# A change to a kernel

A Trainium2 kernel in Tile. Each change is traced through the code before it is run; then its result is given, and at the end why.

## The inputs

From the reference program:

~~~python
kernel_name = 'mk_gnn_resnorm_d2_gnn_r8_4a3870'
~~~

The reference program's inputs, by name, type and shape:

~~~text
x: float32 [12500, 64]
src: int32 [200000]
dst: int32 [200000]
edge_attr_32: float32 [200000, 32]
edge_type_8: int32 [200000]
L0_gnn_u: float32 [16, 32]
L0_gnn_W1: float32 [192, 64]
L0_gnn_b1: float32 [64]
L0_gnn_W2: float32 [160, 64]
L0_gnn_b2: float32 [64]
L1_gnn_fc_weight: float32 [8, 64, 64]
L1_gnn_attn_weight: float32 [8, 128, 1]
~~~

## The kernel

This version passes the check below.

~~~python
from contextlib import ExitStack
import concourse.bass as bass
import concourse.tile as tile
from concourse import mybir
from concourse._compat import with_exitstack
from concourse.bass import ds
from concourse.masks import make_identity
F32 = mybir.dt.float32
BF16 = mybir.dt.bfloat16
I32 = mybir.dt.int32
AF = mybir.ActivationFunctionType
OP = mybir.AluOpType
AX = mybir.AxisListType
ENG = mybir.EngineType
PSUM = bass.MemoryType.PSUM
N, E, D, DE, NR = 12500, 200000, 64, 32, 8
P = 125
NT = N // P
KS = 4
RE = KS * P
S = 2
K = S * KS
NC = E // P
NRUN = E // RE
NG = NRUN // S
RQ = 4
W = 96
NWIN = (N + W - 1) // W
LATE = 1
NS = NG + LATE
NQ1 = 4
Q = 3 * NR + 1
C = D + 1
EPS = 1e-5
@with_exitstack
def gnn_kernel(ctx: ExitStack, tc, x, xT, src, dstp, dst, et, eaT, u, W1, b1, W2, b2, fc, aw, out):
    nc = tc.nc
    consts = ctx.enter_context(tc.tile_pool(name="consts", bufs=1))
    keep = ctx.enter_context(tc.tile_pool(name="keep", bufs=1))
    dram = ctx.enter_context(tc.tile_pool(name="dram", bufs=1, space=bass.MemoryType.DRAM))
    fixed = ctx.enter_context(tc.tile_pool(name="fixed", bufs=1, space=PSUM))
    a_tab = dram.tile([N + W, D], F32, name="a_tab")
    b_tab = dram.tile([N, D], F32, name="b_tab")
    z_tab = dram.tile([N * NR, D + 1], F32, name="z_tab")
    d_tab = dram.tile([N + W, Q], BF16, name="d_tab")
    x1_tab = dram.tile([N, D], F32, name="x1_tab")
    bases = dram.tile([3, NRUN], F32, name="bases")
    rel_tab = dram.tile([NRUN, RE], BF16, name="rel_tab")
    ident = consts.tile([128, 128], F32, name="ident")
    make_identity(nc, ident)
    none = consts.tile([P, 1], F32, name="none")
    nc.vector.memset(none, 0.0)
    eps = consts.tile([P, 1], F32, name="eps")
    nc.vector.memset(eps, EPS)
    iota = consts.tile([128, 128], F32, name="iota")
    nc.gpsimd.iota(iota, pattern=[[1, 128]], base=0, channel_multiplier=0,
                   allow_small_or_imprecise_dtypes=True)
    iota_p = consts.tile([128, 1], F32, name="iota_p")
    nc.gpsimd.iota(iota_p, pattern=[[0, 1]], base=0, channel_multiplier=1,
                   allow_small_or_imprecise_dtypes=True)
    minus_p = consts.tile([128, 1], F32, name="minus_p")
    nc.vector.tensor_scalar_mul(minus_p, iota_p, -1.0)
    steps = consts.tile([P, NWIN], F32, name="steps")
    nc.gpsimd.iota(steps, pattern=[[W, NWIN]], base=0, channel_multiplier=0,
                   allow_small_or_imprecise_dtypes=True)
    firsts = consts.tile([P, NT], F32, name="firsts")
    nc.gpsimd.iota(firsts, pattern=[[P, NT]], base=0, channel_multiplier=0,
                   allow_small_or_imprecise_dtypes=True)
    paces = consts.tile([1, NS], F32, name="paces")
    nc.gpsimd.iota(paces, pattern=[[P, NS]], base=0, channel_multiplier=0,
                   allow_small_or_imprecise_dtypes=True)
    ones_row = consts.tile([1, W], BF16, name="ones_row")
    nc.vector.memset(ones_row, 1.0)
    psc = fixed.tile([128, 512], F32, name="psc")
    nc.vector.tensor_copy(psc[:, :128], iota)
    iota_n, iota_r = psc[:P, :W], psc[:P, :NR]
    w1x = consts.tile([D, 2, D], F32, name="w1x")
    nc.sync.dma_start(w1x, W1[0:2 * D, :].rearrange("(s i) o -> i s o", s=2))
    w1u = consts.tile([DE, D], F32, name="w1u")
    nc.sync.dma_start(w1u, W1[2 * D + DE:, :])
    w2x = consts.tile([2 * D, D], F32, name="w2x")
    nc.sync.dma_start(w2x, W2[0:2 * D, :])
    w2u = consts.tile([DE, D], F32, name="w2u")
    nc.sync.dma_start(w2u, W2[2 * D:, :])
    u0 = consts.tile([DE, 1], F32, name="u0")
    nc.sync.dma_start(u0, u[0:1, :].rearrange("o c -> c o"))
    c1 = consts.tile([P, D], F32, name="c1")
    nc.sync.dma_start(c1, b1.partition_broadcast(P))
    c2 = consts.tile([P, D], F32, name="c2")
    nc.sync.dma_start(c2, b2.partition_broadcast(P))
    fcw = consts.tile([D, NR, D], F32, name="fcw")
    nc.scalar.dma_start(fcw, fc.rearrange("r i o -> i r o"))
    wsd = consts.tile([D, 2, NR], F32, name="wsd")
    src_i = keep.tile([P, NC], I32, name="src_i")
    nc.scalar.dma_start(src_i, src)
    et_i = keep.tile([P, NC], I32, name="et_i")
    nc.scalar.dma_start(et_i, et)
    dst_i = keep.tile([P, NC], I32, name="dst_i")
    nc.scalar.dma_start(dst_i, dstp)
    rel = keep.tile([P, NC], F32, name="rel")
    base_b = keep.tile([P, NRUN], F32, name="base_b")
    row_i = keep.tile([P, NC], I32, name="row_i")
    nc.vector.scalar_tensor_tensor(row_i, src_i, float(NR), et_i, OP.mult, OP.add)
    base_row = keep.tile([1, NRUN], I32, name="base_row")
    count_row = keep.tile([1, NRUN], I32, name="count_row")
    runs_more = keep.tile([1, 1], I32, name="runs_more")
    slot_row = keep.tile([1, NS + 1], I32, name="slot_row")
    dqs = []
    for j in range(2):
        t = keep.tile([P, Q], BF16, name=f"dq{j}")
        nc.vector.memset(t[:, 3 * NR:], 1.0)
        dqs.append(t)
    nodes = ctx.enter_context(ExitStack())
    npool = nodes.enter_context(tc.tile_pool(name="nodes", bufs=1))
    xa = npool.tile([2 * D, N + W], F32, name="xa")
    nc.gpsimd.memset(xa[D:, :], 0.0)
    for j in range(4):
        s = slice(j * (N // 4), (j + 1) * (N // 4))
        nc.sync.dma_start(xa[:D, s], xT[:, s])
    aws = []
    for j in range(4):
        t = npool.tile([128, S, D], F32, name=f"aw{j}")
        for s in range(S):
            nc.scalar.dma_start(t[W:, s, :], W1[2 * D:2 * D + DE, :])
        aws.append(t)
    with (
        tc.tile_pool(name="pre", bufs=1) as pre,
        tc.tile_pool(name="pre2", bufs=2) as pre2,
        tc.tile_pool(name="pre_ps", bufs=2, space=PSUM) as pps,
    ):
        for c, wu in ((c1, w1u), (c2, w2u)):
            ps = pps.tile([P, 4, 2 * D], F32, tag="ab", name="ps_c")
            nc.tensor.matmul(ps[:, 0, :D], u0.to_broadcast([DE, P]), wu, start=True, stop=True)
            nc.vector.tensor_add(c, c, ps[:, 0, :D])
        for j in range(NT // 4):
            ps = pps.tile([P, 4, 2 * D], F32, tag="ab", name="ps_ab")
            for i in range(4):
                t = j * 4 + i
                nc.tensor.matmul(ps[:, i, :], xa[:D, t * P:(t + 1) * P], w1x, start=True, stop=True)
            a_s = pre2.tile([P, 4, D], F32, name="a_s", bufs=4)
            b_s = pre2.tile([P, 4, D], F32, name="b_s", bufs=4)
            nc.scalar.copy(b_s, ps[:, :, D:])
            nc.vector.tensor_add(a_s, ps[:, :, :D], c1[:, None, :].to_broadcast([P, 4, D]))
            rows = slice(j * 4 * P, (j + 1) * 4 * P)
            nc.sync.dma_start(b_tab[rows, :].rearrange("(i p) d -> p i d", p=P), b_s)
            nc.scalar.dma_start(a_tab[rows, :].rearrange("(i p) d -> p i d", p=P), a_s)
        zero = pre.tile([W, D], F32, name="zero")
        nc.vector.memset(zero, 0.0)
        nc.scalar.dma_start(a_tab[N:, :], zero)
        zero_q = pre.tile([W, Q], BF16, name="zero_q")
        nc.vector.memset(zero_q, 0.0)
        nc.scalar.dma_start(d_tab[N:, :], zero_q)
        NQ = NRUN // RQ
        dg = pre.tile([NQ, RQ, RE], I32, name="dg")
        nc.sync.dma_start(dg, dst.rearrange("(q r) e -> q r e", r=RQ))
        low = pre.tile([NQ, RQ], F32, name="low")
        nc.vector.tensor_reduce(low, dg, AX.X, OP.min)
        nc.sync.dma_start(bases[0].rearrange("(q r) -> q r", r=RQ), low)
        dr = pre.tile([NQ, RQ, RE], BF16, name="dr")
        nc.vector.tensor_sub(dr, dg, low.unsqueeze(2).to_broadcast([NQ, RQ, RE]))
        nc.sync.dma_start(rel_tab.rearrange("(q r) e -> q r e", r=RQ), dr)
        high = pre.tile([NQ, RQ], F32, name="high")
        nc.vector.tensor_reduce(high, dg, AX.X, OP.max)
        nc.vector.tensor_sub(high, high, low)
        past = pre.tile([NQ, RQ, NWIN], F32, name="past")
        nc.vector.tensor_tensor(past, steps[:NQ, None, :].to_broadcast([NQ, RQ, NWIN]),
                                high.unsqueeze(2).to_broadcast([NQ, RQ, NWIN]), OP.is_le)
        count = pre.tile([NQ, RQ], F32, name="count")
        nc.vector.tensor_reduce(count, past, AX.X, OP.add)
        nc.sync.dma_start(bases[1].rearrange("(q r) -> q r", r=RQ), count)
        begun = pre.tile([NQ, RQ, NT], F32, name="begun")
        nc.vector.tensor_tensor(begun, firsts[:NQ, None, :].to_broadcast([NQ, RQ, NT]),
                                low.unsqueeze(2).to_broadcast([NQ, RQ, NT]), OP.is_le)
        at = pre.tile([NQ, RQ], F32, name="at")
        nc.vector.tensor_reduce(at, begun, AX.X, OP.add)
        nc.vector.tensor_scalar(at, at, -1.0, float(P), OP.add, OP.mult)
        nc.sync.dma_start(bases[2].rearrange("(q r) -> q r", r=RQ), at)
        both = pre.tile([1, 3, NRUN], F32, name="both")
        nc.sync.dma_start(both, bases.rearrange("(o s) r -> o s r", o=1))
        nc.vector.tensor_copy(base_row, both[:, 0, :])
        nc.vector.tensor_copy(count_row, both[:, 1, :])
        more = pre.tile([1, 1], F32, name="more")
        nc.vector.tensor_reduce(more, both[:, 1, :], AX.X, OP.max)
        one = pre.tile([1, 1], F32, name="one")
        nc.vector.tensor_scalar(one, more, 1.5, None, OP.is_lt)
        nc.vector.tensor_scalar(more, more, 1.5, float(NRUN), OP.is_ge, OP.mult)
        nc.vector.tensor_copy(runs_more, more)
        lo = [pre.tile([1, 2 * NS], F32, name=f"lo{i}") for i in range(2)]
        for t in lo:
            nc.vector.memset(t, float(N))
        nc.vector.tensor_reduce(lo[0][:, :NG - 1], both[:, 2, S:].rearrange("o (g s) -> o g s", s=S), AX.X, OP.min)
        step = 1
        while step < NS:
            nc.vector.tensor_tensor(lo[1][:, :NS], lo[0][:, :NS], lo[0][:, step:step + NS], OP.min)
            lo.reverse()
            step *= 2
        up = [pre.tile([1, 2 * NS], F32, name=f"up{i}") for i in range(2)]
        for t in up:
            nc.vector.memset(t, float(P))
        nc.vector.scalar_tensor_tensor(up[0][:, NS:], lo[0][:, :NS], one, paces, OP.mult, OP.subtract)
        step = 1
        while step < NS:
            nc.vector.tensor_tensor(up[1][:, NS:], up[0][:, NS:], up[0][:, NS - step:2 * NS - step], OP.min)
            up.reverse()
            step *= 2
        done = pre.tile([1, NS], F32, name="done")
        nc.vector.scalar_tensor_tensor(done, up[0][:, NS:], float(P), paces, OP.min, OP.add)
        nc.vector.tensor_copy(slot_row[:, NS:], done[:, NS - 1:])
        nc.vector.tensor_scalar(slot_row[:, :NS], done, -float(P), 0.0, OP.add, OP.max)
        nc.sync.dma_start(base_b, bases[0].partition_broadcast(P))
        nc.vector.tensor_sub(
            rel.rearrange("p (r k) -> p r k", k=KS), dst_i.rearrange("p (r k) -> p r k", k=KS),
            base_b.unsqueeze(2).to_broadcast([P, NRUN, KS]))
        for s in range(2):
            awb = pre2.tile([D, NR, D], F32, name="awb")
            nc.scalar.dma_start(awb, aw[:, s * D:(s + 1) * D].partition_broadcast(D))
            nc.vector.tensor_mul(awb, awb, fcw)
            nc.vector.tensor_reduce(wsd[:, s, :], awb, AX.X, OP.add)
    def window_of(row, at, *engines):
        return nc.values_load(row[0:1, at], engines=engines, min_val=0, max_val=N - 1,
                              skip_runtime_bounds_check_because="a destination, so a node")
    def each_window(body):
        last = nc.values_load(runs_more[0:1, 0:1], min_val=0, max_val=NRUN)
        with tc.For_i(0, last) as r:
            n = nc.values_load(count_row[0:1, ds(r, 1)], min_val=1, max_val=NWIN)
            with tc.For_i(1, n) as w:
                body(r, w)
    def spread(psum, row, n):
        ps = psum.tile([W, n, 512], F32, name="ps_row")
        for s in range(n):
            nc.tensor.matmul(ps[:, s, :RE], ones_row, row[:, s, :], start=True, stop=True)
        return ps[:, :, :RE]
    def choose(work, rel_of, n):
        oh = work.tile([P, n * KS, W], F32, name="oh")
        nc.vector.tensor_tensor(oh, iota_n[:, None, :].to_broadcast([P, n * KS, W]),
                                rel_of.unsqueeze(2).to_broadcast([P, n * KS, W]), OP.is_equal)
        return oh
    def further(work, r, w):
        chunks = ds(r * KS, KS)
        idx = work.tile([P, KS], I32, name="x_idx")
        nc.vector.tensor_copy(idx, src_i[:, chunks])
        rl = work.tile([P, KS], F32, name="x_rel")
        nc.vector.tensor_scalar(rl, dst_i[:, chunks], base_b[:, ds(r, 1)], None, OP.subtract)
        nc.vector.tensor_scalar(rl, rl, steps[:, ds(w, 1)], None, OP.subtract)
        row_i = work.tile([1, RE], I32, name="x_row_i")
        nc.sync.dma_start(row_i, dst[ds(r, 1), :])
        nc.vector.tensor_scalar(row_i, row_i, base_b[0:1, ds(r, 1)], None, OP.subtract)
        row = work.tile([1, 1, RE], BF16, name="x_row")
        nc.vector.tensor_scalar(row[:, 0, :], row_i, steps[0:1, ds(w, 1)], None, OP.subtract)
        base = nc.s_assert_within(
            window_of(base_row, ds(r, 1), ENG.DVE, ENG.SP) + w * W, 0, N - 1,
            skip_runtime_bounds_check_because="the window holds a destination of the run")
        return idx, rl, row, base
    def sum0(work, psum, n, idx, rel_of, row_of, ea_of, wins_of, aw_t):
        row = row_of()
        cb = work.tile([128, n, RE], F32, name="cb", bufs=4)
        nc.sync.dma_start(cb[W:, :, :], ea_of.rearrange("r c e -> c r e"))
        for s, b in enumerate(wins_of(ENG.SP)):
            nc.sync.dma_start(aw_t[:W, s, :], a_tab[ds(b, W), :])
        bg = work.tile([P, n * KS, D], F32, name="bg", bufs=4)
        for k in range(n * KS):
            nc.gpsimd.indirect_dma_start(
                out=bg[:, k, :], out_offset=None, in_=b_tab[:, :],
                in_offset=bass.IndirectOffsetOnAxis(ap=idx[:, k:k + 1], axis=0))
        yield
        ps_row = spread(psum, row, n)
        yield
        nc.vector.tensor_scalar(cb[:W, :, :], ps_row, iota_p[:W], None, OP.is_equal)
        yield
        pm = psum.tile([P, n * KS, D], F32, name="pm")
        for k in range(n * KS):
            s, i = divmod(k, KS)
            nc.tensor.matmul(pm[:, k, :], cb[:, s, i * P:(i + 1) * P], aw_t[:, s, :], start=True, stop=True)
        oh = choose(work, rel_of, n)
        yield
        msg = work.tile([P, n * KS, D], F32, name="msg")
        nc.vector.tensor_add(msg, pm, bg)
        nc.scalar.activation(msg, msg, AF.Relu)
        yield
        pa = psum.tile([128, n, W], F32, name="pa")
        for k in range(n * KS):
            s, i = divmod(k, KS)
            nc.tensor.matmul(pa[D:, s, :], msg[:, k, :], oh[:, k, :], start=(i == 0), stop=(i == KS - 1))
        yield
        wins = wins_of(ENG.DVE)
        yield
        for s, b in enumerate(wins):
            mine = xa[D:, ds(b, W)]
            nc.vector.tensor_add(mine, mine, pa[D:, s, :])
    def parts(work, v, to, shape):
        rest = work.tile(shape, F32, name="rest")
        nc.vector.tensor_copy(to(0), v)
        nc.vector.tensor_sub(rest, v, to(0))
        nc.vector.tensor_copy(to(1), rest)
        nc.vector.tensor_sub(to(2), rest, to(1))
    def finish0(work, psum, n0_of, dq):
        n0 = n0_of(ENG.DVE)
        yield
        xs = work.tile([2 * D, P], F32, name="xs")
        nc.vector.tensor_copy(xs, xa[:, ds(n0, P)])
        n0 = n0_of(ENG.SP)
        xn = work.tile([P, D], F32, name="xn")
        nc.sync.dma_start(xn, x[ds(n0, P), :])
        yield
        po = psum.tile([P, D], F32, name="po")
        nc.tensor.matmul(po, xs, w2x, start=True, stop=True)
        yield
        y = work.tile([P, D], F32, name="y")
        nc.vector.tensor_add(y, po, c2)
        nc.vector.scalar_tensor_tensor(y, y, 0.0, xn, OP.max, OP.add)
        st = work.tile([P, nc.vector.BN_STATS_DIM], F32, name="ln_st")
        nc.vector.bn_stats(out=st, in_=y)
        mv = work.tile([P, nc.vector.BN_AGGR_DIM], F32, name="ln_mv")
        nc.vector.bn_aggr(out=mv, in_=st)
        v = work.tile([P, 1], F32, name="ln_v1")
        nc.scalar.activation(v, mv[:, 1:2], AF.Sqrt, bias=eps)
        yield
        nc.vector.reciprocal(v, v)
        x1 = work.tile([P, D], F32, name="x1")
        nc.vector.tensor_scalar(x1, y, mv[:, 0:1], v, OP.subtract, OP.mult)
        nc.sync.dma_start(x1_tab[ds(n0, P), :], x1)
        yield
        px = psum.tile([D, P], F32, name="px")
        nc.tensor.transpose(px, x1, ident[:P, :P])
        yield
        x1T = work.tile([D, P], F32, name="x1T")
        nc.vector.tensor_copy(x1T, px)
        yield
        pz = psum.tile([P, NR, D], F32, name="pz")
        nc.tensor.matmul(pz, x1T, fcw, start=True, stop=True)
        yield
        pw = psum.tile([P, D], F32, name="pw")
        nc.tensor.matmul(pw[:, :2 * NR], x1T, wsd.rearrange("d s r -> d (s r)"), start=True, stop=True)
        yield
        z = work.tile([P, NR, D + 1], F32, name="z")
        nc.scalar.copy(z[:, :, :D], pz)
        nc.vector.tensor_copy(z[:, :, D], pw[:, :NR])
        nc.sync.dma_start(
            z_tab[ds(n0 * NR, P * NR), :].rearrange("(p r) c -> p (r c)", r=NR),
            z.rearrange("p r c -> p (r c)"))
        parts(work, pw[:, NR:2 * NR], lambda i: dq[:, i * NR:(i + 1) * NR], [P, NR])
        nc.sync.dma_start(d_tab[ds(n0, P), :], dq)
    def slot(i):
        return lambda engine: nc.values_load(
            slot_row[0:1, i:i + 1], engines=[engine], min_val=0, max_val=N - P,
            skip_runtime_bounds_check_because="the first node of a tile")
    def row_load(work, g):
        def load():
            row = work.tile([1, S, RE], BF16, name="row", bufs=4)
            nc.sync.dma_start(row, rel_tab[g * S:(g + 1) * S, :].rearrange("(o s) e -> o s e", o=1))
            return row
        return load
    def wins_load(g):
        return lambda engine: [window_of(base_row, slice(g * S + s, g * S + s + 1), engine) for s in range(S)]
    def all_of(pieces):
        for _ in pieces:
            pass
    class Banks:
        def __init__(self, pool, tags={}, **bufs):
            self.pool, self.tags, self.bufs = pool, tags, bufs
        def tile(self, shape, dt, name):
            return self.pool.tile(shape, dt, name=name, tag=self.tags.get(name, name), bufs=self.bufs.get(name, 1))
    groups, slots = {}, {}
    def group(g):
        if 0 <= g < NG:
            next(groups[g], None)
    def node(i):
        if 0 <= i < NS:
            next(slots[i], None)
    with (
        tc.tile_pool(name="l0", bufs=2) as work,
        tc.tile_pool(name="l0_ps", bufs=1, space=PSUM) as pool,
        tc.manual_schedule(),
    ):
        psum = Banks(pool, {"po": "small", "pw": "small"})
        for i in range(-3, NS + 2):
            g = i + 3
            if g < NG:
                c = slice(g * K, (g + 1) * K)
                groups[g] = sum0(work, psum, S, src_i[:, c], rel[:, c], row_load(work, g),
                                 eaT[g * S:(g + 1) * S], wins_load(g), aws[g % 4])
            if 0 <= i < NS:
                slots[i] = finish0(work, psum, slot(i), dqs[i % 2])
            group(i + 3)
            node(i - 2)
            group(i)
            node(i - 1)
            node(i - 2)
            group(i)
            group(i + 2)
            group(i)
            node(i)
            node(i - 1)
            node(i - 2)
            node(i - 1)
            group(i)
            node(i)
            node(i - 1)
            group(i + 3)
            group(i + 1)
            node(i)
    with (
        tc.tile_pool(name="r0", bufs=1) as work,
        tc.tile_pool(name="r0_ps", bufs=1, space=PSUM) as psum,
    ):
        def more0(r, w):
            idx, rl, row, base = further(work, r, w)
            all_of(sum0(work, psum, 1, idx, rl, lambda: row, eaT[ds(r, 1)], lambda engine: [base], aws[0]))
        each_window(more0)
    with (
        tc.tile_pool(name="r0n", bufs=1) as work,
        tc.tile_pool(name="r0n_ps", bufs=1, space=PSUM) as psum,
    ):
        begin = nc.values_load(slot_row[0:1, NS:], min_val=0, max_val=N)
        with tc.For_i(begin, N, P) as n0:
            at = nc.s_assert_within(n0, 0, N - P, skip_runtime_bounds_check_because="the first node of a tile")
            all_of(finish0(work, psum, lambda engine: at, dqs[0]))
    nodes.close()
    late = ctx.enter_context(tc.tile_pool(name="late", bufs=1))
    acc = late.tile([C, N + W], F32, name="acc")
    top = late.tile([C, N + W], F32, name="top")
    for t in (acc, top):
        nc.scalar.copy(t, none[:D + 1].to_broadcast([C, N + W]))
    def sum1(work, psum, n, idx, rel_of, et_of, row_of, wins_of):
        row = row_of()
        dw = work.tile([W, n, Q], BF16, name="dw", bufs=4)
        for s, b in enumerate(wins_of(ENG.SP)):
            nc.sync.dma_start(dw[:, s, :], d_tab[ds(b, W), :])
        zg = work.tile([P, n * KS, C], F32, name="zg", bufs=4)
        for k in range(n * KS):
            nc.gpsimd.indirect_dma_start(
                out=zg[:, k, :], out_offset=None, in_=z_tab[:, :],
                in_offset=bass.IndirectOffsetOnAxis(ap=idx[:, k:k + 1], axis=0))
        yield
        off = work.tile([W, n, RE], BF16, name="off")
        for s in range(n):
            ps_row = psum.tile([W, 512], F32, name="ps_row")
            nc.tensor.matmul(ps_row[:, :RE], ones_row, row[:, s, :], start=True, stop=True)
            nc.scalar.activation(off[:, s, :], ps_row[:, :RE], AF.Abs, bias=minus_p[:W])
            yield
        ohT = work.tile([W, n, RE], BF16, name="ohT", bufs=3)
        nc.scalar.activation(ohT, off, AF.Relu, bias=1.0, scale=-1.0)
        yield
        oh = choose(work, rel_of, n)
        yield
        pq = psum.tile([P, n * KS, Q + 4], F32, name="pq")
        for k in range(n * KS):
            s, i = divmod(k, KS)
            nc.tensor.matmul(pq[:, k, :Q], ohT[:, s, i * P:(i + 1) * P], dw[:, s, :], start=True, stop=True)
        yield
        er = work.tile([P, n * KS, NR], F32, name="er")
        nc.vector.tensor_tensor(er, iota_r[:, None, :].to_broadcast([P, n * KS, NR]),
                                et_of.unsqueeze(2).to_broadcast([P, n * KS, NR]), OP.is_equal)
        ed = work.tile([P, n * KS, 3, NR], F32, name="ed")
        nc.vector.tensor_tensor(ed, pq[:, :, :3 * NR].rearrange("p k (j r) -> p k j r", j=3),
                                er.unsqueeze(2).to_broadcast([P, n * KS, 3, NR]), OP.mult)
        e = work.tile([P, n * KS], F32, name="e")
        nc.vector.tensor_reduce(e, ed.rearrange("p k j r -> p k (j r)"), AX.X, OP.add)
        yield
        nc.vector.tensor_add(e, e, zg[:, :, D])
        nc.vector.scalar_tensor_tensor(e, e, 0.0, pq[:, :, 3 * NR], OP.max, OP.mult)
        pt = psum.tile([128, n * (W + P)], F32, name="pt")
        tp = pt[:P, :n * W].rearrange("p (s w) -> p s w", s=n)
        tt = pt[:W, n * W:].rearrange("p (s e) -> p s e", s=n)
        t = work.tile([P, n, W], F32, name="t")
        for i in range(KS):
            for s in range(n):
                k = s * KS + i
                to = t if i == KS - 1 else tp
                if i == 0:
                    nc.vector.tensor_scalar(to[:, s, :], oh[:, k, :], e[:, k:k + 1], None, OP.mult)
                else:
                    nc.vector.scalar_tensor_tensor(to[:, s, :], oh[:, k, :], e[:, k:k + 1], tp[:, s, :],
                                                   OP.mult, OP.max)
        for s in range(n):
            nc.tensor.transpose(tt[:, s, :], t[:, s, :], ident[:P, :P])
        yield
        m = work.tile([W, n], F32, name="m")
        nc.vector.tensor_reduce(m, tt, AX.X, OP.max)
        mq = work.tile([W, n, 3], BF16, name="mq")
        parts(work, m, lambda i: mq[:, :, i], [W, n])
        yield
        for k in range(n * KS):
            s, i = divmod(k, KS)
            nc.tensor.matmul(pq[:, k, Q:Q + 3], ohT[:, s, i * P:(i + 1) * P], mq[:, s, :], start=True, stop=True)
        yield
        em = work.tile([P, n * KS], F32, name="em")
        nc.vector.tensor_reduce(em, pq[:, :, Q:Q + 3], AX.X, OP.add)
        nc.vector.tensor_sub(e, e, em)
        wz = work.tile([P, n * KS, C], F32, name="wz")
        nc.scalar.activation(pq[:, :, Q + 3], e, AF.Exp)
        nc.scalar.activation(wz[:, :, D], e, AF.Exp)
        yield
        nc.vector.tensor_mul(wz[:, :, :D], zg[:, :, :D], pq[:, :, Q + 3:].to_broadcast([P, n * KS, D]))
        yield
        pb = psum.tile([C, n, 512], F32, name="pb")[:, :, :4 * W].rearrange("c s (j w) -> c s j w", j=4)
        ph = pb[:, :, 3, :]
        for s in range(n):
            nc.tensor.matmul(pb[:, s, 0, :], m[:, s:s + 1].to_broadcast([W, C]), ident[:W, :W],
                             start=True, stop=True)
        for k in range(n * KS):
            s, i = divmod(k, KS)
            nc.tensor.matmul(ph[:, s, :], wz[:, k, :], oh[:, k, :], start=(i == 0), stop=(i == KS - 1))
        yield
        wins = wins_of(ENG.DVE)
        yield
        d = work.tile([C, n, W], F32, name="d")
        for s, b in enumerate(wins):
            most = top[:, ds(b, W)]
            nc.vector.tensor_sub(d[:, s, :], most, pb[:, s, 0, :])
            nc.vector.tensor_max(most, most, pb[:, s, 0, :])
        r = work.tile([C, 2, n, W], F32, name="r")
        fe = work.tile([C, n, W], F32, name="fe")
        nc.scalar.activation(r[:, 0, :, :], d, AF.Relu)
        nc.scalar.activation(fe, r[:, 0, :, :], AF.Exp, scale=-1.0)
        nc.scalar.activation(r[:, 1, :, :], d, AF.Relu, scale=-1.0)
        nc.scalar.activation(pb[:, :, 1, :], r[:, 1, :, :], AF.Exp, scale=-1.0)
        yield
        for s, b in enumerate(wins):
            mine = acc[:, ds(b, W)]
            nc.vector.tensor_mul(pb[:, s, 2, :], ph[:, s, :], fe[:, s, :])
            nc.vector.tensor_mul(mine, mine, pb[:, s, 1, :])
            nc.vector.tensor_add(mine, mine, pb[:, s, 2, :])
    def finish1(work, psum, n0_of, y, mv):
        n0 = n0_of(ENG.DVE)
        yield
        own = work.tile([C, P], F32, name="own")
        nc.vector.tensor_copy(own, acc[:, ds(n0, P)])
        n0 = n0_of(ENG.SP)
        xn = work.tile([P, D], F32, name="xn1")
        nc.sync.dma_start(xn, x1_tab[ds(n0, P), :])
        yield
        pl = psum.tile([P, C], F32, name="pl")
        nc.tensor.transpose(pl, own, ident[:C, :C])
        yield
        den = work.tile([P, 1], F32, name="den")
        nc.vector.tensor_scalar_max(den, pl[:, D:], 1e-30)
        nc.vector.reciprocal(den, den)
        nc.vector.scalar_tensor_tensor(y, pl[:, :D], den, xn, OP.mult, OP.add)
        st = work.tile([P, nc.vector.BN_STATS_DIM], F32, name="ln_st")
        nc.vector.bn_stats(out=st, in_=y)
        nc.vector.bn_aggr(out=mv, in_=st)
    def scale1(work, n0s_of, y, mv):
        n = len(n0s_of)
        v = work.tile([P, n], F32, name="ln_v")
        nc.scalar.activation(v, mv[:, :n, 1], AF.Sqrt, bias=eps)
        again = work.tile([1, 1], F32, name="again")
        nc.scalar.activation(again, none[:1], AF.Exp)
        nc.vector.reciprocal(v, v)
        for j, n0_of in enumerate(n0s_of):
            nc.vector.tensor_scalar(y[:, j, :], y[:, j, :], mv[:, j, 0:1], v[:, j:j + 1], OP.subtract, OP.mult)
            nc.sync.dma_start(out[ds(n0_of(ENG.SP), P), :], y[:, j, :])
    with (
        tc.tile_pool(name="l1", bufs=2) as work,
        tc.tile_pool(name="l1_ps", bufs=1, space=PSUM) as pool,
        tc.manual_schedule(),
    ):
        psum = Banks(pool, pq=2)
        groups, slots, ys = {}, {}, {}
        for i in range(-3, NS + 2):
            g = i + 3
            if g < NG:
                c = slice(g * K, (g + 1) * K)
                groups[g] = sum1(work, psum, S, row_i[:, c], rel[:, c], et_i[:, c], row_load(work, g), wins_load(g))
            j = i - 1
            if 0 <= j < NS:
                if j % NQ1 == 0:
                    ys[j // NQ1] = (work.tile([P, NQ1, D], F32, name="y1"),
                                    work.tile([P, NQ1, nc.vector.BN_AGGR_DIM], F32, name="ln_mv"))
                y, mv = ys[j // NQ1]
                slots[j] = finish1(work, psum, slot(j), y[:, j % NQ1, :], mv[:, j % NQ1, :])
            group(i + 3)
            group(i + 2)
            group(i)
            group(i + 2)
            group(i + 2)
            group(i + 1)
            group(i - 1)
            node(i - 1)
            group(i)
            group(i)
            group(i + 1)
            group(i - 1)
            group(i)
            node(i - 2)
            group(i - 1)
            node(i - 1)
            group(i)
            group(i)
            group(i + 1)
            node(i - 1)
            j = i - 2
            if 0 <= j < NS and (j % NQ1 == NQ1 - 1 or j == NS - 1):
                scale1(work, [slot(q) for q in range(j - j % NQ1, j + 1)], *ys[j // NQ1])
    with (
        tc.tile_pool(name="r1", bufs=1) as work,
        tc.tile_pool(name="r1_ps", bufs=1, space=PSUM) as psum,
    ):
        def more1(r, w):
            idx, rl, row, base = further(work, r, w)
            chunks = ds(r * KS, KS)
            etx = work.tile([P, KS], I32, name="x_et")
            nc.vector.tensor_copy(etx, et_i[:, chunks])
            nc.vector.tensor_copy(idx, row_i[:, chunks])
            all_of(sum1(work, psum, 1, idx, rl, etx, lambda: row, lambda engine: [base]))
        each_window(more1)
    with (
        tc.tile_pool(name="r1n", bufs=1) as work,
        tc.tile_pool(name="r1n_ps", bufs=1, space=PSUM) as psum,
    ):
        begin = nc.values_load(slot_row[0:1, NS:], min_val=0, max_val=N)
        with tc.For_i(begin, N, P) as n0:
            at = nc.s_assert_within(n0, 0, N - P, skip_runtime_bounds_check_because="the first node of a tile")
            y = work.tile([P, 1, D], F32, name="y1")
            mv = work.tile([P, 1, nc.vector.BN_AGGR_DIM], F32, name="ln_mv")
            all_of(finish1(work, psum, lambda engine: at, y[:, 0, :], mv[:, 0, :]))
            scale1(work, [lambda engine: at], y, mv)
def kernel(x, src, dst, edge_attr_32, edge_type_8, L0_gnn_u, L0_gnn_W1, L0_gnn_b1, L0_gnn_W2,
           L0_gnn_b2, L1_gnn_fc_weight, L1_gnn_attn_weight):
    import numpy as np
    import concourse.bacc as bacc
    from concourse.bass_utils import run_bass_kernel_spmd
    x, src, dst, ea, et = (np.asarray(a) for a in (x, src, dst, edge_attr_32, edge_type_8))
    by_chunk = [a.reshape(NC, P).T for a in (src, dst, et)]
    given = {
        "x": x,
        "xT": x.T,
        "src": by_chunk[0],
        "dstp": by_chunk[1],
        "dst": dst.reshape(NRUN, RE),
        "et": by_chunk[2],
        "eaT": ea.reshape(NRUN, RE, DE).transpose(0, 2, 1),
        "u": L0_gnn_u,
        "W1": L0_gnn_W1,
        "b1": L0_gnn_b1,
        "W2": L0_gnn_W2,
        "b2": L0_gnn_b2,
        "fc": L1_gnn_fc_weight,
        "aw": np.asarray(L1_gnn_attn_weight)[:, :, 0],
    }
    nc = bacc.Bacc("TRN2", target_bir_lowering=False, num_devices=1)
    arrays, args = {}, []
    for name, a in given.items():
        a = np.ascontiguousarray(a)
        arrays[f"in_{name}"] = a
        args.append(nc.dram_tensor(f"in_{name}", a.shape, mybir.dt.from_np(a.dtype), kind="ExternalInput").ap())
    args.append(nc.dram_tensor("out", (N, D), F32, kind="ExternalOutput").ap())
    with tile.TileContext(nc) as tc:
        gnn_kernel(tc, *args)
    r = run_bass_kernel_spmd(nc, [arrays], core_ids=[0])
    return r.results[0]["out"]
~~~

## The check

Each version is built for the chip and then run in the instruction-level simulator with its race detector on. The run must end, and the outputs must be finite and agree with the reference within bounds. A version can fail by a data race, a semaphore race, a deadlock, NaN or inf, wrong values, a read of memory that it has not written, or a refusal by the build. The simulator fills memory that was never written with NaN and refuses most reads of bytes that still belong to an earlier tile. Tile gives a tile its slot at its first write; tiles of one tag take their slots in the order in which the code first writes them, while other ready work may be reordered; a deadlock over slots is found when the kernel is built. The race detector takes semaphore waits and drains, with what follows from them, as order. Queue order serves between TensorE's matmuls and transposes, except in the row-tile case below; on another engine it does not order a compute instruction's write after an earlier compute instruction's read, whatever the distance. It also counts as data races, when nothing orders them, two engines on one PSUM bank and 32-partition quadrant, reads included; two matmuls from different row tiles of one tiling mode into one bank and quadrant; and two Pool instructions in which different Q7 cores both read or both write the same 16 partitions, the cores being counted from each operand's start partition. A wait on an engine's compute instruction covers its earlier compute instructions. Most reads of SBUF or PSUM bytes last written under another tensor's name are refused, padding included.

## Change 1, to the kernel above

~~~diff
--- before.py
+++ after.py
@@ -15,15 +15,18 @@
 PSUM = bass.MemoryType.PSUM
 N, E, D, DE, NR = 12500, 200000, 64, 32, 8
 P = 125
+EC = 128
 NT = N // P
 KS = 4
-RE = KS * P
+RE = KS * EC
 S = 2
 K = S * KS
-NC = E // P
-NRUN = E // RE
-NG = NRUN // S
 RQ = 4
+NCE = -(-E // EC)
+NRE = -(-NCE // KS)
+NRUN = -(-NRE // RQ) * RQ
+NC = NRUN * KS
+NG = -(-NRE // S)
 W = 96
 NWIN = (N + W - 1) // W
 LATE = 1
@@ -60,7 +63,7 @@
                    allow_small_or_imprecise_dtypes=True)
     minus_p = consts.tile([128, 1], F32, name="minus_p")
     nc.vector.tensor_scalar_mul(minus_p, iota_p, -1.0)
-    steps = consts.tile([P, NWIN], F32, name="steps")
+    steps = consts.tile([128, NWIN], F32, name="steps")
     nc.gpsimd.iota(steps, pattern=[[W, NWIN]], base=0, channel_multiplier=0,
                    allow_small_or_imprecise_dtypes=True)
     firsts = consts.tile([P, NT], F32, name="firsts")
@@ -73,7 +76,7 @@
     nc.vector.memset(ones_row, 1.0)
     psc = fixed.tile([128, 512], F32, name="psc")
     nc.vector.tensor_copy(psc[:, :128], iota)
-    iota_n, iota_r = psc[:P, :W], psc[:P, :NR]
+    iota_n, iota_r = psc[:EC, :W], psc[:EC, :NR]
     w1x = consts.tile([D, 2, D], F32, name="w1x")
     nc.sync.dma_start(w1x, W1[0:2 * D, :].rearrange("(s i) o -> i s o", s=2))
     w1u = consts.tile([DE, D], F32, name="w1u")
@@ -91,15 +94,15 @@
     fcw = consts.tile([D, NR, D], F32, name="fcw")
     nc.scalar.dma_start(fcw, fc.rearrange("r i o -> i r o"))
     wsd = consts.tile([D, 2, NR], F32, name="wsd")
-    src_i = keep.tile([P, NC], I32, name="src_i")
+    src_i = keep.tile([EC, NC], I32, name="src_i")
     nc.scalar.dma_start(src_i, src)
-    et_i = keep.tile([P, NC], I32, name="et_i")
+    et_i = keep.tile([EC, NC], I32, name="et_i")
     nc.scalar.dma_start(et_i, et)
-    dst_i = keep.tile([P, NC], I32, name="dst_i")
+    dst_i = keep.tile([EC, NC], I32, name="dst_i")
     nc.scalar.dma_start(dst_i, dstp)
-    rel = keep.tile([P, NC], F32, name="rel")
-    base_b = keep.tile([P, NRUN], F32, name="base_b")
-    row_i = keep.tile([P, NC], I32, name="row_i")
+    rel = keep.tile([EC, NC], F32, name="rel")
+    base_b = keep.tile([EC, NRUN], F32, name="base_b")
+    row_i = keep.tile([EC, NC], I32, name="row_i")
     nc.vector.scalar_tensor_tensor(row_i, src_i, float(NR), et_i, OP.mult, OP.add)
     base_row = keep.tile([1, NRUN], I32, name="base_row")
     count_row = keep.tile([1, NRUN], I32, name="count_row")
@@ -207,10 +210,10 @@
         nc.vector.scalar_tensor_tensor(done, up[0][:, NS:], float(P), paces, OP.min, OP.add)
         nc.vector.tensor_copy(slot_row[:, NS:], done[:, NS - 1:])
         nc.vector.tensor_scalar(slot_row[:, :NS], done, -float(P), 0.0, OP.add, OP.max)
-        nc.sync.dma_start(base_b, bases[0].partition_broadcast(P))
+        nc.sync.dma_start(base_b, bases[0].partition_broadcast(EC))
         nc.vector.tensor_sub(
             rel.rearrange("p (r k) -> p r k", k=KS), dst_i.rearrange("p (r k) -> p r k", k=KS),
-            base_b.unsqueeze(2).to_broadcast([P, NRUN, KS]))
+            base_b.unsqueeze(2).to_broadcast([EC, NRUN, KS]))
         for s in range(2):
             awb = pre2.tile([D, NR, D], F32, name="awb")
             nc.scalar.dma_start(awb, aw[:, s * D:(s + 1) * D].partition_broadcast(D))
@@ -231,15 +234,22 @@
             nc.tensor.matmul(ps[:, s, :RE], ones_row, row[:, s, :], start=True, stop=True)
         return ps[:, :, :RE]
     def choose(work, rel_of, n):
-        oh = work.tile([P, n * KS, W], F32, name="oh")
-        nc.vector.tensor_tensor(oh, iota_n[:, None, :].to_broadcast([P, n * KS, W]),
-                                rel_of.unsqueeze(2).to_broadcast([P, n * KS, W]), OP.is_equal)
+        oh = work.tile([EC, n * KS, W], F32, name="oh")
+        nc.vector.tensor_tensor(oh, iota_n[:, None, :].to_broadcast([EC, n * KS, W]),
+                                rel_of.unsqueeze(2).to_broadcast([EC, n * KS, W]), OP.is_equal)
         return oh
+    def gather(to, table, idx, chunks):
+        for k in range(chunks):
+            nc.gpsimd.indirect_dma_start(
+                out=to[:, k, :], out_offset=None, in_=table[:, :],
+                in_offset=bass.IndirectOffsetOnAxis(ap=idx[:, k:k + 1], axis=0))
+        if chunks < to.shape[1]:
+            nc.gpsimd.memset(to[:, chunks:, :], 0.0)
     def further(work, r, w):
         chunks = ds(r * KS, KS)
-        idx = work.tile([P, KS], I32, name="x_idx")
+        idx = work.tile([EC, KS], I32, name="x_idx")
         nc.vector.tensor_copy(idx, src_i[:, chunks])
-        rl = work.tile([P, KS], F32, name="x_rel")
+        rl = work.tile([EC, KS], F32, name="x_rel")
         nc.vector.tensor_scalar(rl, dst_i[:, chunks], base_b[:, ds(r, 1)], None, OP.subtract)
         nc.vector.tensor_scalar(rl, rl, steps[:, ds(w, 1)], None, OP.subtract)
         row_i = work.tile([1, RE], I32, name="x_row_i")
@@ -251,29 +261,26 @@
             window_of(base_row, ds(r, 1), ENG.DVE, ENG.SP) + w * W, 0, N - 1,
             skip_runtime_bounds_check_because="the window holds a destination of the run")
         return idx, rl, row, base
-    def sum0(work, psum, n, idx, rel_of, row_of, ea_of, wins_of, aw_t):
+    def sum0(work, psum, n, chunks, idx, rel_of, row_of, ea_of, wins_of, aw_t):
         row = row_of()
         cb = work.tile([128, n, RE], F32, name="cb", bufs=4)
         nc.sync.dma_start(cb[W:, :, :], ea_of.rearrange("r c e -> c r e"))
         for s, b in enumerate(wins_of(ENG.SP)):
             nc.sync.dma_start(aw_t[:W, s, :], a_tab[ds(b, W), :])
-        bg = work.tile([P, n * KS, D], F32, name="bg", bufs=4)
-        for k in range(n * KS):
-            nc.gpsimd.indirect_dma_start(
-                out=bg[:, k, :], out_offset=None, in_=b_tab[:, :],
-                in_offset=bass.IndirectOffsetOnAxis(ap=idx[:, k:k + 1], axis=0))
+        bg = work.tile([EC, n * KS, D], F32, name="bg", bufs=4)
+        gather(bg, b_tab, idx, chunks)
         yield
         ps_row = spread(psum, row, n)
         yield
         nc.vector.tensor_scalar(cb[:W, :, :], ps_row, iota_p[:W], None, OP.is_equal)
         yield
-        pm = psum.tile([P, n * KS, D], F32, name="pm")
+        pm = psum.tile([EC, n * KS, D], F32, name="pm")
         for k in range(n * KS):
             s, i = divmod(k, KS)
-            nc.tensor.matmul(pm[:, k, :], cb[:, s, i * P:(i + 1) * P], aw_t[:, s, :], start=True, stop=True)
+            nc.tensor.matmul(pm[:, k, :], cb[:, s, i * EC:(i + 1) * EC], aw_t[:, s, :], start=True, stop=True)
         oh = choose(work, rel_of, n)
         yield
-        msg = work.tile([P, n * KS, D], F32, name="msg")
+        msg = work.tile([EC, n * KS, D], F32, name="msg")
         nc.vector.tensor_add(msg, pm, bg)
         nc.scalar.activation(msg, msg, AF.Relu)
         yield
@@ -344,14 +351,18 @@
         return lambda engine: nc.values_load(
             slot_row[0:1, i:i + 1], engines=[engine], min_val=0, max_val=N - P,
             skip_runtime_bounds_check_because="the first node of a tile")
+    def span(g):
+        n = min(S, NRE - g * S)
+        return n, min(n * KS, NCE - g * K), slice(g * K, g * K + n * KS)
     def row_load(work, g):
         def load():
-            row = work.tile([1, S, RE], BF16, name="row", bufs=4)
-            nc.sync.dma_start(row, rel_tab[g * S:(g + 1) * S, :].rearrange("(o s) e -> o s e", o=1))
+            n = span(g)[0]
+            row = work.tile([1, n, RE], BF16, name="row", bufs=4)
+            nc.sync.dma_start(row, rel_tab[g * S:g * S + n, :].rearrange("(o s) e -> o s e", o=1))
             return row
         return load
     def wins_load(g):
-        return lambda engine: [window_of(base_row, slice(g * S + s, g * S + s + 1), engine) for s in range(S)]
+        return lambda engine: [window_of(base_row, slice(g * S + s, g * S + s + 1), engine) for s in range(span(g)[0])]
     def all_of(pieces):
         for _ in pieces:
             pass
@@ -376,9 +387,9 @@
         for i in range(-3, NS + 2):
             g = i + 3
             if g < NG:
-                c = slice(g * K, (g + 1) * K)
-                groups[g] = sum0(work, psum, S, src_i[:, c], rel[:, c], row_load(work, g),
-                                 eaT[g * S:(g + 1) * S], wins_load(g), aws[g % 4])
+                n, chunks, c = span(g)
+                groups[g] = sum0(work, psum, n, chunks, src_i[:, c], rel[:, c], row_load(work, g),
+                                 eaT[g * S:g * S + n], wins_load(g), aws[g % 4])
             if 0 <= i < NS:
                 slots[i] = finish0(work, psum, slot(i), dqs[i % 2])
             group(i + 3)
@@ -405,7 +416,7 @@
     ):
         def more0(r, w):
             idx, rl, row, base = further(work, r, w)
-            all_of(sum0(work, psum, 1, idx, rl, lambda: row, eaT[ds(r, 1)], lambda engine: [base], aws[0]))
+            all_of(sum0(work, psum, 1, KS, idx, rl, lambda: row, eaT[ds(r, 1)], lambda engine: [base], aws[0]))
         each_window(more0)
     with (
         tc.tile_pool(name="r0n", bufs=1) as work,
@@ -421,48 +432,46 @@
     top = late.tile([C, N + W], F32, name="top")
     for t in (acc, top):
         nc.scalar.copy(t, none[:D + 1].to_broadcast([C, N + W]))
-    def sum1(work, psum, n, idx, rel_of, et_of, row_of, wins_of):
+    def sum1(work, psum, n, chunks, idx, rel_of, et_of, row_of, wins_of):
         row = row_of()
         dw = work.tile([W, n, Q], BF16, name="dw", bufs=4)
         for s, b in enumerate(wins_of(ENG.SP)):
             nc.sync.dma_start(dw[:, s, :], d_tab[ds(b, W), :])
-        zg = work.tile([P, n * KS, C], F32, name="zg", bufs=4)
-        for k in range(n * KS):
-            nc.gpsimd.indirect_dma_start(
-                out=zg[:, k, :], out_offset=None, in_=z_tab[:, :],
-                in_offset=bass.IndirectOffsetOnAxis(ap=idx[:, k:k + 1], axis=0))
+        zg = work.tile([EC, n * KS, C], F32, name="zg", bufs=4)
+        gather(zg, z_tab, idx, chunks)
         yield
         off = work.tile([W, n, RE], BF16, name="off")
-        for s in range(n):
-            ps_row = psum.tile([W, 512], F32, name="ps_row")
-            nc.tensor.matmul(ps_row[:, :RE], ones_row, row[:, s, :], start=True, stop=True)
-            nc.scalar.activation(off[:, s, :], ps_row[:, :RE], AF.Abs, bias=minus_p[:W])
+        for s in range(S):
+            if s < n:
+                ps_row = psum.tile([W, 512], F32, name="ps_row")
+                nc.tensor.matmul(ps_row[:, :RE], ones_row, row[:, s, :], start=True, stop=True)
+                nc.scalar.activation(off[:, s, :], ps_row[:, :RE], AF.Abs, bias=minus_p[:W])
             yield
         ohT = work.tile([W, n, RE], BF16, name="ohT", bufs=3)
         nc.scalar.activation(ohT, off, AF.Relu, bias=1.0, scale=-1.0)
         yield
         oh = choose(work, rel_of, n)
         yield
-        pq = psum.tile([P, n * KS, Q + 4], F32, name="pq")
+        pq = psum.tile([EC, n * KS, Q + 4], F32, name="pq")
         for k in range(n * KS):
             s, i = divmod(k, KS)
-            nc.tensor.matmul(pq[:, k, :Q], ohT[:, s, i * P:(i + 1) * P], dw[:, s, :], start=True, stop=True)
-        yield
-        er = work.tile([P, n * KS, NR], F32, name="er")
-        nc.vector.tensor_tensor(er, iota_r[:, None, :].to_broadcast([P, n * KS, NR]),
-                                et_of.unsqueeze(2).to_broadcast([P, n * KS, NR]), OP.is_equal)
-        ed = work.tile([P, n * KS, 3, NR], F32, name="ed")
+            nc.tensor.matmul(pq[:, k, :Q], ohT[:, s, i * EC:(i + 1) * EC], dw[:, s, :], start=True, stop=True)
+        yield
+        er = work.tile([EC, n * KS, NR], F32, name="er")
+        nc.vector.tensor_tensor(er, iota_r[:, None, :].to_broadcast([EC, n * KS, NR]),
+                                et_of.unsqueeze(2).to_broadcast([EC, n * KS, NR]), OP.is_equal)
+        ed = work.tile([EC, n * KS, 3, NR], F32, name="ed")
         nc.vector.tensor_tensor(ed, pq[:, :, :3 * NR].rearrange("p k (j r) -> p k j r", j=3),
-                                er.unsqueeze(2).to_broadcast([P, n * KS, 3, NR]), OP.mult)
-        e = work.tile([P, n * KS], F32, name="e")
+                                er.unsqueeze(2).to_broadcast([EC, n * KS, 3, NR]), OP.mult)
+        e = work.tile([EC, n * KS], F32, name="e")
         nc.vector.tensor_reduce(e, ed.rearrange("p k j r -> p k (j r)"), AX.X, OP.add)
         yield
         nc.vector.tensor_add(e, e, zg[:, :, D])
         nc.vector.scalar_tensor_tensor(e, e, 0.0, pq[:, :, 3 * NR], OP.max, OP.mult)
-        pt = psum.tile([128, n * (W + P)], F32, name="pt")
-        tp = pt[:P, :n * W].rearrange("p (s w) -> p s w", s=n)
+        pt = psum.tile([128, n * (W + EC)], F32, name="pt")
+        tp = pt[:EC, :n * W].rearrange("p (s w) -> p s w", s=n)
         tt = pt[:W, n * W:].rearrange("p (s e) -> p s e", s=n)
-        t = work.tile([P, n, W], F32, name="t")
+        t = work.tile([EC, n, W], F32, name="t")
         for i in range(KS):
             for s in range(n):
                 k = s * KS + i
@@ -473,7 +482,7 @@
                     nc.vector.scalar_tensor_tensor(to[:, s, :], oh[:, k, :], e[:, k:k + 1], tp[:, s, :],
                                                    OP.mult, OP.max)
         for s in range(n):
-            nc.tensor.transpose(tt[:, s, :], t[:, s, :], ident[:P, :P])
+            nc.tensor.transpose(tt[:, s, :], t[:, s, :], ident[:EC, :EC])
         yield
         m = work.tile([W, n], F32, name="m")
         nc.vector.tensor_reduce(m, tt, AX.X, OP.max)
@@ -482,16 +491,16 @@
         yield
         for k in range(n * KS):
             s, i = divmod(k, KS)
-            nc.tensor.matmul(pq[:, k, Q:Q + 3], ohT[:, s, i * P:(i + 1) * P], mq[:, s, :], start=True, stop=True)
-        yield
-        em = work.tile([P, n * KS], F32, name="em")
+            nc.tensor.matmul(pq[:, k, Q:Q + 3], ohT[:, s, i * EC:(i + 1) * EC], mq[:, s, :], start=True, stop=True)
+        yield
+        em = work.tile([EC, n * KS], F32, name="em")
         nc.vector.tensor_reduce(em, pq[:, :, Q:Q + 3], AX.X, OP.add)
         nc.vector.tensor_sub(e, e, em)
-        wz = work.tile([P, n * KS, C], F32, name="wz")
+        wz = work.tile([EC, n * KS, C], F32, name="wz")
         nc.scalar.activation(pq[:, :, Q + 3], e, AF.Exp)
         nc.scalar.activation(wz[:, :, D], e, AF.Exp)
         yield
-        nc.vector.tensor_mul(wz[:, :, :D], zg[:, :, :D], pq[:, :, Q + 3:].to_broadcast([P, n * KS, D]))
+        nc.vector.tensor_mul(wz[:, :, :D], zg[:, :, :D], pq[:, :, Q + 3:].to_broadcast([EC, n * KS, D]))
         yield
         pb = psum.tile([C, n, 512], F32, name="pb")[:, :, :4 * W].rearrange("c s (j w) -> c s j w", j=4)
         ph = pb[:, :, 3, :]
@@ -560,8 +569,9 @@
         for i in range(-3, NS + 2):
             g = i + 3
             if g < NG:
-                c = slice(g * K, (g + 1) * K)
-                groups[g] = sum1(work, psum, S, row_i[:, c], rel[:, c], et_i[:, c], row_load(work, g), wins_load(g))
+                n, chunks, c = span(g)
+                groups[g] = sum1(work, psum, n, chunks, row_i[:, c], rel[:, c], et_i[:, c],
+                                 row_load(work, g), wins_load(g))
             j = i - 1
             if 0 <= j < NS:
                 if j % NQ1 == 0:
@@ -599,10 +609,10 @@
         def more1(r, w):
             idx, rl, row, base = further(work, r, w)
             chunks = ds(r * KS, KS)
-            etx = work.tile([P, KS], I32, name="x_et")
+            etx = work.tile([EC, KS], I32, name="x_et")
             nc.vector.tensor_copy(etx, et_i[:, chunks])
             nc.vector.tensor_copy(idx, row_i[:, chunks])
-            all_of(sum1(work, psum, 1, idx, rl, etx, lambda: row, lambda engine: [base]))
+            all_of(sum1(work, psum, 1, KS, idx, rl, etx, lambda: row, lambda engine: [base]))
         each_window(more1)
     with (
         tc.tile_pool(name="r1n", bufs=1) as work,
@@ -621,15 +631,19 @@
     import concourse.bacc as bacc
     from concourse.bass_utils import run_bass_kernel_spmd
     x, src, dst, ea, et = (np.asarray(a) for a in (x, src, dst, edge_attr_32, edge_type_8))
-    by_chunk = [a.reshape(NC, P).T for a in (src, dst, et)]
+    more = NC * EC - E
+    srcp, etp, dstp, dstr = (np.pad(a, (0, more), mode="edge") for a in (src, et, dst, dst))
+    dstp[E:] = 1 << 20
+    by_chunk = [a.reshape(NC, EC).T for a in (srcp, dstp, etp)]
+    eap = np.pad(ea, ((0, more), (0, 0)))
     given = {
         "x": x,
         "xT": x.T,
         "src": by_chunk[0],
         "dstp": by_chunk[1],
-        "dst": dst.reshape(NRUN, RE),
+        "dst": dstr.reshape(NRUN, RE),
         "et": by_chunk[2],
-        "eaT": ea.reshape(NRUN, RE, DE).transpose(0, 2, 1),
+        "eaT": eap.reshape(NRUN, RE, DE).transpose(0, 2, 1),
         "u": L0_gnn_u,
         "W1": L0_gnn_W1,
         "b1": L0_gnn_b1,
~~~

### Trace

1. Diff by hunk.
- Constants: `EC = 128`, `RE = KS * EC` = 512, `NCE`, `NRE`, `NRUN`, `NC` and `NG` are redefined.
- `steps` grows to 128 partitions, and `iota_n, iota_r` become `psc[:EC, ...]`.
- `src_i`, `et_i`, `dst_i`, `rel`, `base_b` and `row_i` become `[EC, ...]`. The broadcast of `bases[0]` is to EC.
- `choose` works on EC partitions. A new `gather` ends in a `nc.gpsimd.memset`.
- `further` and `sum0` take EC shapes, and `sum0` takes `chunks`.
- `span`, `row_load` and `wins_load` give a short last group, and both main loops use them.
- `sum1` takes EC shapes, a loop `for s in range(S)` with `if s < n`, and `pt` of `n * (W + EC)` columns.
- `more0` and `more1` pass `KS`. The host pads edges, with `dstp[E:] = 1 << 20`.

2. Constants by hand. 200000/128 = 1562.5, so NCE = 1563. NRE = ceil(1563/4) = 391, NRUN = 392, NC = 1568, NG = 196, NS = 197. Padding is 1568·128 − 200000 = 704 edges. NQ = 392/4 = 98, so `dg` is [98, 4, 512], and `steps[:NQ]` and `firsts[:NQ]` have enough rows. Spans: g=0 gives (2, 8, 0:8); g=100 gives (2, 8, 800:808); g=195 gives n = min(2, 391−390) = 1, chunks = min(4, 1563−1560) = 3, slice 1560:1564.

3. Do the slot computations still fit? `lo[0][:, :NG - 1]` has 195 columns, and `both[:, 2, S:]` has 390 values, or 195 pairs. Run 391 is all padding, but its `dstr` rows carry the last destination, so its `low` is the last node and cannot lower a minimum. Columns 195 and up hold N. The largest step is 128: `step:step + NS` ends at 325 of 394, and `NS - step` = 69. Slot i waits for the bases of groups i+1 onward, as its definition requires, and 197 slots cover 100 node tiles; any remainder goes to the `For_i(begin, N, P)` loop. The sizes agree.

4. PSUM. Does a 512-wide row still fit its bank? `ps[:, s, :RE]` is 512·4 = 2048 B, exactly one bank, which is the limit the Trainium skill's PSUM page gives for one matmul output. `pm` is 8·64·4 = 2048 B. `pt` is 2·(96+128)·4 = 1792 B, one bank. `pq` is 8·29·4 = 928 B. Layer 0 takes `ps_row` 2, `pm` 1, `pa` 1, `small` 1, `px` 1, `pz` 1 and `psc` 1, making 8. Layer 1 takes `ps_row` 1, `pq` 2, `pt` 1, `pb` 2, `pl` 1 and `psc` 1, making 8. Both fit.

5. SBUF growth. `cb` rises from 4000 to 4096 B in 4 buffers, while `row`, `off` and `ohT` rise by under 50 B each per buffer. The `keep` tiles fall from 6400 to 6272 B each. The net change is a few hundred bytes at most, so no sum is needed.

6. Partition agreement. `further` subtracts `base_b[:, ds(r, 1)]` and `steps[:, ds(w, 1)]` from a 128-partition operand; both now have 128 partitions. The iota writes all 128 rows of `steps`. `psc[:, :128]` is written on 128 partitions before any read. `ident[:EC, :EC]` is the whole identity, and `tt[:, s, :]` is [96, 128]. In `pa`, lhsT `msg[:, k, :]` and rhs `oh[:, k, :]` both contract over 128. `pm` with M=128 touches the same four quadrants as M=125. All are legal.

7. Is anything unwritten read in group 195? `bg` is [128, 4, 64]: chunks 0..2 are gathered, and `to[:, chunks:, :]` zeroes chunk 3. `zg` is treated the same, column D included. `cb` holds all 512 columns, from `eaT` (zero-padded on the host) and from `ps_row`. `aw_t[:W, 0, :]` is loaded, and only s=0 is used. `dw` has n=1. In `sum1`, s=0 writes `off`; s=1 only yields, so stage counts stay those of full groups. `pq`, `pt` and `pb` are sized by n and read by n. No unwritten byte is reached.

8. Is the memset ordered? Pool's neighbours are the indirect DMAs of the same tile, which write chunks 0..2, disjoint bytes. The slot's former readers precede the tile's first write, a gather issued from Pool, whose wait sits on the issuing sequencer per the Trainium skill's DMA page; the memset follows that wait on Pool. Readers on VectorE get their own semaphore waits from Tile. Two memsets start at partition 0, so each core writes its own partitions. SBUF is a legal Pool target. No race appears here.

9. Values at padding. `rel` there is 2^20 − base, exact in fp32, and never equals 0..95, so `oh` is zero for every padded edge. Their messages are multiplied by zero and must only be finite. In layer 0, `msg` comes from `a_tab`, zero edge features and `bg`, all finite. In layer 1, chunk 1562's padded half repeats the last real source, type and destination, so its score equals a real edge's. Chunk 1563 has `zg` = 0, giving a finite `e`; `m` is the last node's maximum, and e−em is a moderate number, so Exp does not overflow. Could the zero in `t` disturb m? Other window columns already give zeros for real edges, and scores are clipped by `OP.max` with 0.0. The sums are unchanged.

10. Does a padded edge extend a run's window? `dg` reads `dst`, which is `dstr` with edge values, so `high - low` is that of real edges; run 391 has count 1. The value 2^20 reaches only `dst_i`. If destinations were not sorted, the low of run 390 would merely shift; the windows still cover all values. `rel_tab` differences are as exact as earlier.

11. Rare paths. `eaT[ds(r, 1)]`, `dst[ds(r, 1), :]` and `count_row` all have 392 rows, and `runs_more` is 392 or 0. `more0` gathers KS chunks with valid padded sources. `sum1` with n=1 has one more empty yield, harmless under `all_of`.

12. Host unpacking. The generator order (src, et, dst, dst) matches `srcp, etp, dstp, dstr`; `by_chunk` is (src, dstp, et) and is used at indices 0, 1, 2. `eap` has 200704 rows = 392·512. It is consistent.

13. Late binding. `row_load` and `wins_load` call `span(g)` with their own g, and `n, chunks` are passed by value into the generators, so later loop trips do not alter them.

14. Forecast: a pass is expected. The riskiest new access is the read of chunk 1563 in `bg` and `zg`, closed by `nc.gpsimd.memset(to[:, chunks:, :], 0.0)`; what remains is an unforeseen build limit on the shorter tiles.

Verdict before the run: it passes the check (chance of passing: 87 in 100).

### Result

The version passed the check. It also gave the right result on a Trainium2 chip.

## Why change 1 passed

A near version deadlocked:

~~~text
DeadlockException: Deadlock detected!
Tile oh_53991 (needed by I-53992, InstTensorTensor from kernel.py::238) is waiting for a slot of tag 'oh' (without tag= or offset=, a tile's tag is its name) of pool 'l1' (bufs=2); all of that tag's slots are held by oh_53874, oh_53989.
If the tiles on a line above must be live at the same time, raise bufs= for their tag or give some of them another tag.
  line 661, in kernel: with tile.TileContext(nc) as tc:
~~~

From that version to this one:

~~~diff
--- before.py
+++ after.py
@@ -442,8 +442,9 @@
         yield
         off = work.tile([W, n, RE], BF16, name="off")
-        for s in range(n):
-            ps_row = psum.tile([W, 512], F32, name="ps_row")
-            nc.tensor.matmul(ps_row[:, :RE], ones_row, row[:, s, :], start=True, stop=True)
-            nc.scalar.activation(off[:, s, :], ps_row[:, :RE], AF.Abs, bias=minus_p[:W])
+        for s in range(S):
+            if s < n:
+                ps_row = psum.tile([W, 512], F32, name="ps_row")
+                nc.tensor.matmul(ps_row[:, :RE], ones_row, row[:, s, :], start=True, stop=True)
+                nc.scalar.activation(off[:, s, :], ps_row[:, :RE], AF.Abs, bias=minus_p[:W])
             yield
         ohT = work.tile([W, n, RE], BF16, name="ohT", bufs=3)
~~~

The riskiest place is the short last group in layer 1. `span(195)` gives n = 1, and `sum1` advances one piece per `group` call. The version's loop, `for s in range(S):` with `if s < n:` and an unconditional `yield`, keeps every group at 16 pieces, matching its 1 + 3 + 3 + 6 + 3 calls. Piece 5, `choose`, therefore falls on the first `group(i + 1)` call.

Each trip then needs two `oh` slots: group i's tile, read last by the `ph` matmuls in piece 13, and group i+1's. The pool has `bufs=2`.

With `for s in range(n):`, group 195 has 15 pieces, so its `choose` moves to the third `group(i + 2)` call at i = 193, ahead of group 194's. Groups 193 and 195 then hold both slots when group 194 asks. The message names no groups, but it agrees: `oh_53991` waits while `oh_53874` and `oh_53989` hold the tag. Likely these are groups 194, 193 and 195.

Group 193's remaining VectorE work, such as reducing `tt` into `m`, is written after that request; that the `tc.manual_schedule()` block keeps this order is an inference. The rule that puts group 195's `oh` ahead of group 194's, first writes in code order within one tag, is the check's, and the message shows the full tag.

Layer 0 has no per-s yield.

The trace in hindsight. Step 7 decided it: "s=1 only yields, so stage counts stay those of full groups". It noted the property but did not connect it to the two `oh` slots or run the call schedule, so the main risk was closed only in part. Step 14 named the read of chunk 1563 in `bg` and `zg` as the riskiest access; the near version's failure lay in the yields.

Step 5, "The `keep` tiles fall from 6400 to 6272 B each": true of the five `[EC, NC]` tiles; `base_b` falls from 1600 to 1568 B. Step 9, "`m` is the last node's maximum": `m` is `[W, n]`, one maximum per window column. Step 10, "the low of run 390 would merely shift": it would not shift, since the padding repeats the last real destination, which is in run 390 already. Step 11 gives `count_row` 392 rows; it is `[1, NRUN]`, with 392 columns.

The pass, with the right result on chip, settles the doubts on padding values and the memset for the inputs run; the `more1` path is not shown to have run.

To carry over. When a shorter last group goes through a generator pipeline driven by a fixed sequence of calls, check that it yields as often as a full group; otherwise a tile of it can be first written ahead of an older group's and take that group's slot.
